# A change to a kernel

A Trainium2 kernel in raw Bass. Each change is traced through the code before it is run; then its result is given, and at the end why.

## The inputs

From the reference program:

~~~python
kernel_name = 'mk_cond_resid_d2_seqx_r2_5f345b'
_drawn_inputs = setup_inputs
def setup_inputs(seed: int=0):
    np.random.seed(seed)
    _w = jnp.asarray
    def _rec_inputs():
        import jax
        import jax.numpy as jnp
        _rk = jax.random.key(seed)
        x = -7.109e-05 + 0.9999 * jax.random.normal(jax.random.fold_in(_rk, 1), (128, 128, 1024), jnp.float32)
        _lenS = 128 - jax.random.randint(jax.random.fold_in(_rk, 7), (128,), 0, max(1, 128 // 4) + 1, jnp.int32)
        _lenS2 = 128 - jax.random.randint(jax.random.fold_in(_rk, 8), (128,), 0, max(1, 128 // 4) + 1, jnp.int32)
        itok_B_1_198 = jax.random.randint(jax.random.fold_in(_rk, 11), (128,), 1, 199, jnp.int32)
        itok_B_0_6 = jax.random.randint(jax.random.fold_in(_rk, 12), (128,), 0, 7, jnp.int32)
        return (x, itok_B_1_198, itok_B_0_6)
    x, itok_B_1_198, itok_B_0_6 = _rec_inputs()
    def _L0_cond_setup():
        import jax, jax.numpy as jnp
        import numpy as np
        B, C, T = (128, 128, 1024)
        S, D = (200, 128)
        key = jax.random.key(seed)
        k1, k2, k3 = jax.random.split(key, 3)
        x = jax.random.normal(k1, (B, C, T), dtype=jnp.float32)
        conditions = jax.random.randint(k2, (B,), 0, S, dtype=jnp.int64)
        weights = jax.random.normal(k3, (S, C, D), dtype=jnp.float32) / jnp.sqrt(jnp.float32(C))
        return {'x': x, 'conditions': conditions, 'weights': weights}
    _L0_cond_all = _L0_cond_setup()
    _L0_cond_in = {k: v for k, v in _L0_cond_all.items() if k in ('weights',)}
    del _L0_cond_all
    def _L1_cond_setup():
        import jax, jax.numpy as jnp
        import numpy as np
        B, T, D_IN, D_OUT = (16, 1024, 1024, 1024)
        N_ADAPTERS, RANK = (8, 16)
        key = jax.random.key(seed)
        k_x, k_w, k_a, k_b, k_s, k_idx = jax.random.split(key, 6)
        x = jax.random.normal(k_x, (B, T, D_IN), dtype=jnp.float32)
        W = jax.random.normal(k_w, (D_OUT, D_IN), dtype=jnp.float32) * (1.0 / np.sqrt(D_IN))
        A = jax.random.normal(k_a, (N_ADAPTERS, RANK, D_IN), dtype=jnp.float32) * 0.02
        Bm = jax.random.normal(k_b, (N_ADAPTERS, D_OUT, RANK), dtype=jnp.float32) * 0.02
        scalings = jnp.ones((N_ADAPTERS,), dtype=jnp.float32)
        adapter_idx = jax.random.randint(k_idx, (B,), 0, N_ADAPTERS, dtype=jnp.int32)
        return {'x': x, 'W': W, 'A': A, 'Bm': Bm, 'scalings': scalings, 'adapter_idx': adapter_idx}
    _L1_cond_all = _L1_cond_setup()
    _L1_cond_in = {k: v for k, v in _L1_cond_all.items() if k in ('W', 'A', 'Bm', 'scalings')}
    del _L1_cond_all
    return {'x': x, 'itok_B_1_198': itok_B_1_198, 'itok_B_0_6': itok_B_0_6, 'L0_cond_weights': _L0_cond_in['weights'], 'L1_cond_W': _L1_cond_in['W'], 'L1_cond_A': _L1_cond_in['A'], 'L1_cond_Bm': _L1_cond_in['Bm'], 'L1_cond_scalings': _L1_cond_in['scalings']}
def setup_inputs(seed=0):
    import zlib
    import numpy as np
    out = dict(_drawn_inputs(seed))
    spreads = {'L1_cond_scalings': (1.0, 0.2)}
    factors = {}
    for name, (base, spread) in spreads.items():
        noise = np.random.default_rng([zlib.crc32(name.encode()), seed]).standard_normal(out[name].shape)
        drawn = base * np.exp(spread * noise) if base else spread * noise
        out[name] = jnp.asarray(drawn.astype(out[name].dtype))
    for name, factor in factors.items():
        out[name] = (out[name] * factor).astype(out[name].dtype)
    return out
~~~

## The kernel

This version passes the check below. Parts that the changes do not touch are left out, as marked.

~~~python
from contextlib import ExitStack
import concourse.bass as bass
from concourse import mybir
F32 = mybir.dt.float32
F32R = mybir.dt.float32r
I32 = mybir.dt.int32
ALU = mybir.AluOpType
AF = mybir.ActivationFunctionType
P = 128
HALF = 512
KH = 4
NPROD = 7
def bass_cond_then_lora(nc: bass.Bass, x_t, cond, adapter, cond_w, w_t, a_t, b_t, scalings, out):
    B, _, K, C = x_t.shape
# ... lines 15 to 18 left out
    NP = B // 2
# ... lines 20 to 22 left out
    QUARTER = HALF // 2
# ... lines 24 to 28 left out
    Z11, Z22, Z12, Z21 = range(4)
    with ExitStack() as ctx:
# ... lines 31 to 34 left out
        def sem(name):
            return ctx.enter_context(nc.semaphore(name))
# ... lines 37 to 40 left out
        x_raw0 = sb("x_raw0", [P, 2, K * C], F32)
        with nc.sbuf_tensor("arena", [P, 9216], F32) as arena:
# ... lines 43 to 54 left out
        z_parts = [sb(f"z_parts{s}", [P, 2, HALF], F32R) for s in range(2)]
# ... lines 56 to 59 left out
        wc_hi = sb("wc_hi", [P, 2, D], F32R)
        wc_lo = sb("wc_lo", [P, 2, D], F32R)
        ident = sb("ident", [P, P], F32)
# ... lines 63 to 67 left out
        B11, B12, B22, B21 = (arena[:, 1024 + 2048 * q:1024 + 2048 * (q + 1)] for q in range(4))
        T1 = T2 = N4 = B11
        T3 = B12
        x_raw = (x_raw0[:, :, :], x_raw1[:, :, :])
        out_sb = [out_a[:, 0, :], out_a[:, 1, :], out_b[:, 0, :], out_b[:, 1, :]]
        def quarter(r, c):
# ... lines 74 to 79 left out
        def y_parts(n):
# ... lines 81 to 84 left out
            home, cols = {S1_: (4, 0), S2_: (4, 1), S3_: (5, 0), S4_: (5, 1)}[n]
            cols = slice(cols * QUARTER, (cols + 1) * QUARTER)
# ... lines 87 to 103 left out
        a_ps = [psum(f"a_ps{s}") for s in range(2)]
        b_ps = psum("b_ps")
        d_ps = psum("d_ps")
        c_ps = psum("c_ps")
        xa_ps = psum("xa_ps")
        out_ps = [psum(f"out_ps{h}") for h in range(2)]
        BANK = (0, 1, 0, 2, 0, 1, 0)
        OPENS = (True, True, False, True, False, False, False)
# ... lines 112 to 117 stand in the diff
        b11_loaded = [sem(f"b11_loaded{k}") for k in range(KH)]
        b21_loaded = [sem(f"b21_loaded{h}") for h in range(2)]
        b12_loaded = sem("b12_loaded")
        b22_loaded = [sem(f"b22_loaded{h}") for h in range(2)]
        b_loaded = sem("b_loaded")
        scal_loaded = sem("scal_loaded")
        b_saved = sem("b_saved")
        stored = [sem(f"stored{c}") for c in range(4)]
        zeros_set = sem("zeros_set")
        ident_ready = sem("ident_ready")
        eye_added = sem("eye_added")
        t_ready = sem("t_ready")
        w_hi_ready = sem("w_hi_ready")
        w_lo_ready = sem("w_lo_ready")
# ... lines 132 to 144 left out
        p2_added = sem("p2_added")
# ... lines 146 to 149 left out
        prod_done = sem("prod_done")
# ... lines 151 to 160 left out
        z_hi_ready = sem("z_hi_ready")
        z_lo_ready = sem("z_lo_ready")
        wc_eye_added = sem("wc_eye_added")
        wc_hi_ready = sem("wc_hi_ready")
        wc_lo_ready = sem("wc_lo_ready")
# ... lines 166 to 171 stand in the diff
            def load_x(p, slot):
                sp.dma_start(x_raw[slot], x_t[bass.ds(2 * p, 2), :, :, :].rearrange("b p k c -> p b (k c)")
                             ).then_inc(x_loaded[slot], 16)
            def pick(idx, n, p):
                return [sp.value_load(idx[0:1, bass.ds(2 * p + j, 1)], min_val=0, max_val=n - 1) for j in range(2)]
# ... lines 177 to 187 left out
            def load_b(adapters, j):
                rows = b_scratch[bass.ds(adapters[j], 1), :, :, j * HALF:j * HALF + O].rearrange("a r v o -> (a r v) o")
                for g in range(4):
                    sp.dma_start(b_sel[j][32 * g:32 * (g + 1), :].bitcast(F32), rows).then_inc(b_sel_loaded[j], 16)
            def held(value):
                return value if isinstance(value, int) else sp.snap(value)
            def store(row, c):
                h = CHUNKS[c][1]
                sp.dma_start(out[bass.ds(row, 1), :, h * HALF:(h + 1) * HALF].rearrange("b c t -> (b c) t"),
                             out_sb[c]).then_inc(stored[c], 16)
            def load_w(dst, k0, n, o0, landed):
                sp.dma_start(dst.rearrange("p (k o) -> p k o", k=n),
                             w_t[k0 * P:(k0 + n) * P, o0:o0 + HALF].rearrange("(k p) o -> p k o", p=P)
                             ).then_inc(landed, 16)
            def load_x0(s):
                j, h = s % 2, s // 2
# ... lines 204 to 209 stand in the diff
            load_x0(1)
            load_x0(2)
            load_x0(3)
            load_w(B21[:, 0:1024], KH, 2, 0, b21_loaded[0])
            load_w(B21[:, 1024:2048], KH + 2, 2, 0, b21_loaded[1])
            sp.dma_start(b_raw, b_t).then_inc(b_loaded, 16)
            sp.dma_start(scal[:, :], scalings).then_inc(scal_loaded, 16)
            sp.wait_ge(idx_loaded, 32)
# ... lines 218 to 221 left out
            load_w(B12, 0, KH, HALF, b12_loaded)
            load_wc(conds)
            for c in range(3):
                for v, ready in enumerate((b_hi_ready, b_lo_ready)):
                    sp.wait_ge(ready, c + 1)
                    sp.dma_start(b_scratch[:, :, v, c * HALF:(c + 1) * HALF].rearrange("a r o -> (a r) o"),
# ... lines 228 to 236 stand in the diff
                    conds, adapters = picks(p + 1)
                if loads_a:
                    adapters2 = pick(adapter_sb, NA, p + 2)
                row, before, before1 = held(2 * p), held(2 * p - 2), held(2 * p - 1)
                sp.wait_ge(out_diag_ready, 2 * p)
                store(before1, Z22)
                if loads_x:
                    if slot == 0:
                        sp.wait_ge(x_lo_ready, 6 * p)
                    else:
                        sp.wait_ge(y_lo_ready, 6 * i)
                    sp.wait_ge(xa_done, p + 1)
# ... lines 249 to 252 left out
                sp.wait_ge(out_cross_ready, 2 * p)
                store(before, Z12)
                store(before1, Z21)
                if loads:
                    sp.wait_ge(wc_lo_ready, p + 1)
                    load_wc(conds)
                    sp.wait_ge(lr12_done, p + 1)
                    load_b(adapters, 0)
                    sp.wait_ge(lr1_done, p + 1)
                    load_b(adapters, 1)
                sp.wait_ge(out_diag_ready, 2 * p + 1)
# ... lines 264 to 266 left out
            sp.wait_ge(wc_lo_ready, 1)
            load_wc(conds)
            sp.wait_ge(lr12_done, 1)
            load_b(adapters, 0)
            sp.wait_ge(lr1_done, 1)
# ... lines 272 to 278 stand in the diff
                step(2 * i, i, 1)
                step(2 * i + 1, i, 0)
            step(NP - 2, NP // 2 - 1, 1, loads_x=False)
            step(NP - 1, NP // 2 - 1, 0, loads_x=False, loads=False)
            sp.wait_ge(out_diag_ready, 2 * NP)
# ... lines 284 to 293 stand in the diff
                bank = (a_ps[slot], b_ps, c_ps)[BANK[s]]
                t = slice(k * C, (k + 1) * C)
                for lhs, v in ((x_hi, 0), (x_hi, 1), (x_lo, 0)):
                    mm = nc.tensor.matmul(bank[:, :], lhs[home[s]][:, t], w_parts[s][:, v, k, :],
                                          start=OPENS[s] and k == 0 and v == 0 and lhs is x_hi,
                                          stop=k == KH - 1 and lhs is x_lo, skip_group_check=True)
# ... lines 300 to 321 left out
            def final(p, c):
                j = CHUNKS[c][0]
                pe.wait_ge(z_lo_ready, 4 * p + c + 1)
                zh, zl = z_parts[c % 2][:, 0, :], z_parts[c % 2][:, 1, :]
                o = out_ps[c % 2][:, :]
                nc.tensor.matmul(o, wc_hi[:, j, :], zh, start=True, stop=False)
                nc.tensor.matmul(o, wc_hi[:, j, :], zl, start=False, stop=False)
                nc.tensor.matmul(o, wc_lo[:, j, :], zh, start=False, stop=True).then_inc(final_done, 1)
# ... lines 330 to 340 left out
            def first_pair():
# ... lines 342 to 372 left out
                for k in range(KH):
                    if k % 2 == 0:
                        pe.wait_ge(w_lo_ready, 7 + k // 2)
# ... lines 376 to 380 left out
                for bank, block in ((d_ps, 1), (b_ps, 0)):
                    for k in range(KH):
                        if k % 2 == 0:
                            pe.wait_ge(w_lo_ready, 9 + k // 2)
# ... lines 385 to 392 left out
                low_rank(a_ps[0], 1, 0)
                low_rank(a_ps[0], 1, 1).then_inc(lr1_done, 1)
            def product(s, p, slot, mid=None, second=False):
                if s == 3:
                    pe.wait_ge(y_lo_ready, 1)
# ... lines 398 to 407 stand in the diff
                    if k == 1 and mid is not None:
                        mid()
            def final_z12(p):
                pe.wait_ge(out_diag_ready, 2 * p - 1)
                final(p - 1, Z12)
# ... lines 413 to 415 left out
            def final_z11(p):
                pe.wait_ge(wc_lo_ready, p + 1)
                pe.wait_ge(out_cross_ready, 2 * p - 1)
                final(p, Z11)
            def final_z22(p):
                pe.wait_ge(out_cross_ready, 2 * p)
                final(p, Z22)
            def pair_1():
# ... lines 424 to 429 stand in the diff
                final(0, Z22)
                pe.wait_ge(z_sum_ready, 3)
                product(1, 1, 0, lambda: final_z12(1), second=True)
                pe.wait_ge(m1_ready, 2)
                product(2, 1, 0, lambda: final_z21(1), second=True)
# ... lines 435 to 446 left out
                low_rank(a_ps[1], 1, 1).then_inc(lr1_done, 1)
# ... lines 448 to 472 left out
            def even_pair(p, i, first=False):
# ... lines 474 to 502 left out
                low_rank(a_ps[0], 1, 1).then_inc(lr1_done, 1)
                product(6, p, 1, lambda: final_z11(p))
                final_z22(p)
            def odd_pair(p, i):
                pe.wait_ge(z_lo_ready, 4 * p - 4)
# ... lines 508 to 511 left out
                pe.wait_ge(p2_added, 4 * i)
# ... lines 513 to 525 left out
                low_rank(a_ps[1], 1, 1).then_inc(lr1_done, 1)
# ... lines 527 to 532 left out
            with pe.Fori(2, NP // 2) as i:
                even_pair(2 * i, i)
                odd_pair(2 * i + 1, i)
# ... lines 536 to 542 stand in the diff
                nc.scalar.copy(w_parts[s][:, 0, :, :].rearrange("p k o -> p (k o)")[:, cols], RIGHT[s][:, cols]
                               ).then_inc(w_hi_ready, 1)
# ... lines 545 to 552 left out
            def x_high(s, p, slot, nth, second=False):
                home = OWN if second else HOME
# ... lines 555 to 561 stand in the diff
                nc.scalar.copy(x_hi[home[s]][:, :], left(s, slot)).then_inc(y_hi_ready if s == 3 else x_hi_ready, 1)
            def y_high(n, p, i):
                act.wait_ge(small_done, 7 * i - 6)
                if n == A12_:
                    act.wait_ge(x_loaded[1], 16 * i)
                elif n == A22_:
                    act.wait_ge(x_loaded[0], 16 * (i + 1))
                    act.wait_ge(small_lo_ready, 4)
                else:
                    act.wait_ge(prod_done, 6 * p - 6)
                    act.wait_ge(y_sum_ready, 4 * i - 4 + {S1_: 1, S2_: 2, S4_: 3, S3_: 4}[n])
                nc.scalar.copy(y_parts(n)[0], y_raw(n)).then_inc(y_hi_ready, 1)
            def small_high(n):
                act.wait_ge(small_sum_ready, n + 1)
# ... lines 576 to 582 stand in the diff
                act.wait_ge(small_lo_ready, 4)
                act.wait_ge(m1_ready, p)
                act.wait_ge(small_done, 7 * i - 3)
                nc.scalar.copy(p2_b[:, QUARTER:HALF], c_ps[:, QUARTER:HALF]).then_inc(p2_copied, 1)
            def keep_p4(i):
                act.wait_ge(small_done, 7 * i + 1)
                nc.scalar.copy(p2_b[:, 0:QUARTER], d_ps[:, QUARTER:HALF]).then_inc(p2_copied, 1)
            def z_high(p, c, bank, first=False):
                if c == Z21 and first:
                    act.wait_ge(lr1_done, 1)
                elif c == Z21:
                    act.wait_ge(prod_done, 6 * p)
                else:
                    act.wait_ge(z_sum_ready, 3 * p + c + 1)
                if first and c in (Z11, Z22):
                    act.wait_ge(b_saved, 96)
                else:
                    act.wait_ge(final_done, 4 * p + c - 1)
                src = (m1, m5, u2, bank)[c]
                nc.scalar.copy(z_parts[c % 2][:, 0, :], src[:, :]).then_inc(z_hi_ready, 1)
            def out_copy(p, c, first=False):
                act.wait_ge(final_done, 4 * p + c + 1)
                if not first:
                    act.wait_ge(stored[c], 16 * p)
# ... lines 607 to 613 stand in the diff
                act.wait_ge(prod_done, 6 * p - 5)
                nc.scalar.copy(m1[:, :], bank[:, :]).then_inc(m1_ready, 1)
            def take_m5(p):
                act.wait_ge(prod_done, 6 * p - 4)
                nc.scalar.copy(m5[:, :], b_ps[:, :]).then_inc(m5_ready, 1)
            def take_u2(p, bank):
                act.wait_ge(prod_done, 6 * p - 3)
                nc.scalar.copy(u2[:, :], bank[:, :]).then_inc(u2_ready, 1)
            def xa_high(p, odd, first=False):
                act.wait_ge(xa_done, p + 1)
                if not first:
                    act.wait_ge(lr1_done, p)
                here = slice(odd * C, (odd + 1) * C)
                nc.scalar.copy(xa_t[0][0:64, :], xa_ps[0:64, here]).then_inc(xa_hi_ready, 1)
                nc.scalar.copy(xa_t[1][64:128, :], xa_ps[64:128, here]).then_inc(xa_hi_ready, 1)
            def wc_high(p, first=False):
                act.wait_ge(wc_eye_added, p + 1)
                if not first:
                    act.wait_ge(final_done, 4 * p)
                nc.scalar.copy(wc_hi[:, :, :], wc_raw[:, :, :]).then_inc(wc_hi_ready, 1)
            def load_b11(k):
                act.dma_start(B11[:, HALF * k:HALF * (k + 1)], w_t[k * P:(k + 1) * P, 0:HALF]
                              ).then_inc(b11_loaded[k], 16)
            def load_b1():
                adapter1 = act.value_load(adapter_sb[0:1, 1:2], min_val=0, max_val=NA - 1)
                act.wait_ge(b_saved, 96)
# ... lines 640 to 645 left out
            act.wait_ge(ident_ready, 1)
# ... lines 647 to 650 left out
            for k in range(KH):
                act.wait_ge(eye_added, k + 1)
# ... lines 653 to 661 left out
            nc.scalar.copy(m5[:, :], a_ps[0][:, :]).then_inc(m5_ready, 1)
# ... lines 663 to 668 left out
            for h in range(2):
                act.wait_ge(eye_added, 6 + 2 * h)
                w_high(5, slice(1024 * h, 1024 * (h + 1)))
            xa_high(0, 0, first=True)
            nc.scalar.copy(m1[:, :], a_ps[1][:, :]).then_inc(m1_ready, 1)
            nc.scalar.copy(u2[:, :], a_ps[1][:, :]).then_inc(u2_ready, 1)
# ... lines 675 to 691 stand in the diff
            x_high(3, 1, 0, 1, second=True)
            xa_high(1, 1)
# ... lines 694 to 716 stand in the diff
            x_high(1, 2, 1, 1)
            z_high(1, Z12, a_ps[1])
            out_copy(1, Z11)
            for n in range(4):
                small_high(n)
            def even_pair(p, i, first=False):
                bank = a_ps[0]
                z_high(p - 1, Z21, a_ps[1])
                out_copy(p - 1, Z22)
                x_high(6, p, 1, i)
                y_high(A12_, p, i)
# ... lines 728 to 735 stand in the diff
                if first:
                    take_m5(p)
                    x_high(5, p, 1, i)
# ... lines 739 to 755 left out
            def odd_pair(p, i, last=False):
# ... lines 757 to 775 left out
                z_high(p, Z12, bank)
            even_pair(2, 1, first=True)
            odd_pair(3, 1)
            with act.Fori(2, NP // 2 - 1) as i:
                even_pair(2 * i, i)
# ... lines 781 to 788 stand in the diff
                dve.wait_ge(w_hi_ready, nth)
                nc.vector.tensor_tensor(w_parts[s][:, 1, :, :].rearrange("p k o -> p (k o)")[:, cols],
                                        RIGHT[s][:, cols],
                                        w_parts[s][:, 0, :, :].rearrange("p k o -> p (k o)")[:, cols].bitcast(F32),
                                        ALU.subtract).then_inc(w_lo_ready, 1)
            def right_sum(dst, first, second):
                nc.vector.tensor_tensor(dst, first, second, ALU.subtract).then_inc(t_ready, 1)
            def x0_low(block):
                j, h = block % 2, block // 2
                dve.wait_ge(x0_hi_ready, block + 1)
                nc.vector.tensor_tensor(x_lo[FIRST[block]][:, :], x_raw0[:, j, h * HALF:(h + 1) * HALF],
                                        x_hi[FIRST[block]][:, :].bitcast(F32), ALU.subtract).then_inc(x0_lo_ready, 1)
            def b_low(c):
                src = x_sum[0][:, :] if c == 2 else b_raw[:, c * HALF:(c + 1) * HALF]
                dve.wait_ge(b_hi_ready, c + 1)
                hi, lo = b_parts(c)
                nc.vector.scalar_tensor_tensor(lo, src, scal[:, 0:1], hi.bitcast(F32), ALU.mult, ALU.subtract
                                               ).then_inc(b_lo_ready, 1)
            def x_low(s, p, slot, second=False):
                home = (OWN if second else HOME)[s]
                if s == 3:
                    dve.wait_ge(y_hi_ready, 1)
                else:
                    dve.wait_ge(x_hi_ready, 6 * p + (PLACE if second else MADE)[s] - 5)
                nc.vector.tensor_tensor(x_lo[home][:, :], left(s, slot), x_hi[home][:, :].bitcast(F32), ALU.subtract
                                        ).then_inc(y_lo_ready if s == 3 else x_lo_ready, 1)
            def y_low(n, i):
                hi, lo = y_parts(n)
                dve.wait_ge(y_hi_ready, 6 * i - 5 + n)
                nc.vector.tensor_tensor(lo, y_raw(n), hi.bitcast(F32), ALU.subtract).then_inc(y_lo_ready, 1)
# ... lines 819 to 823 left out
            def add_p1_p6(i):
                dve.wait_ge(small_done, 7 * i - 2)
                dve.wait_ge(m1_ready, 2 * i + 1)
                nc.vector.tensor_tensor(m1[:, :], d_ps[:, :], m1[:, :], ALU.add).then_inc(p2_added, 1)
                dve.wait_ge(p2_added, 4 * i - 3)
                nc.vector.tensor_tensor(m1[:, QUARTER:HALF], d_ps[:, 0:QUARTER], m1[:, QUARTER:HALF], ALU.add
                                        ).then_inc(p2_added, 1)
            def add_p6(i):
                dve.wait_ge(p2_copied, 2 * i - 1)
                nc.vector.tensor_tensor(p2_b[:, QUARTER:HALF], d_ps[:, QUARTER:HALF], p2_b[:, QUARTER:HALF], ALU.add
                                        ).then_inc(p2_added, 1)
# ... lines 835 to 840 left out
            def sum_m1(p, i):
                dve.wait_ge(prod_done, 6 * p - 5)
                dve.wait_ge(p2_copied, 2 * i)
                dve.wait_ge(p2_added, 4 * i)
                nc.vector.tensor_tensor(m1[:, :], a_ps[1][:, :], p2_b[:, :], ALU.add).then_inc(m1_ready, 1)
            def z_sum(p, c, bank, first=False, i=None):
                if c == Z11:
                    dve.wait_ge(lr11_done, p + 1)
                    dve.wait_ge(m1_ready, p + 1)
                    if i is not None:
                        dve.wait_ge(small_done, 7 * i - 1)
                        dve.wait_ge(p2_added, 4 * i - 2)
                elif c == Z22:
                    if first:
                        dve.wait_ge(lr1_done, 1)
                    else:
                        dve.wait_ge(prod_done, 6 * p - 2)
                    dve.wait_ge(m5_ready, p + 1)
                else:
                    dve.wait_ge(lr12_done, p + 1)
                    dve.wait_ge(u2_ready, p + 1)
                    if not first:
                        dve.wait_ge(prod_done, 6 * p - 1)
                acc, held = ((c_ps, m1), (bank, m5), (b_ps, u2))[c]
                nc.vector.tensor_tensor(held[:, :], acc[:, :], held[:, :], ALU.add).then_inc(z_sum_ready, 1)
            def z_low(p, c, bank):
                dve.wait_ge(z_hi_ready, 4 * p + c + 1)
                if c != Z21:
                    dve.wait_ge(z_sum_ready, 3 * p + c + 1)
                src = (m1, m5, u2, bank)[c]
                nc.vector.tensor_tensor(z_parts[c % 2][:, 1, :], src[:, :], z_parts[c % 2][:, 0, :].bitcast(F32),
                                        ALU.subtract).then_inc(z_lo_ready, 1)
            def xa_low(p, odd):
                for j, (here, there) in enumerate(((slice(0, 64), slice(64, 128)), (slice(64, 128), slice(0, 64)))):
                    dve.wait_ge(xa_hi_ready, 2 * p + j + 1)
# ... lines 876 to 881 stand in the diff
                s1, s2 = x_sum[0][:, :], x_sum[1][:, :]
                first, second = {1: (a21, a22), 2: (s1, a11), 4: (a11, a21), 5: (a12, s2)}[s]
                if s == 1:
# ... lines 885 to 891 stand in the diff
                nc.vector.tensor_tensor(left(s, slot), first, second, ALU.add if s == 1 else ALU.subtract
                                        ).then_inc(sum_ready, 1)
            def small_sum(n):
                dst, first, second = ((T1_, B12_, B11_), (T3_, B22_, B12_), (T2_, B22_, T1_), (N4_, B21_, T2_))[n]
                if n:
                    dve.wait_ge(small_sum_ready, n)
                nc.vector.tensor_tensor(dst, first, second, ALU.subtract).then_inc(small_sum_ready, 1)
# ... lines 899 to 903 left out
            def wc_low(p):
                dve.wait_ge(wc_hi_ready, p + 1)
                nc.vector.tensor_tensor(wc_lo[:, :, :], wc_raw[:, :, :], wc_hi[:, :, :].bitcast(F32), ALU.subtract
                                        ).then_inc(wc_lo_ready, 1)
            def out_copy(p, c):
# ... lines 909 to 919 stand in the diff
            w_low(3, 6, slice(1024, 2048))
# ... lines 921 to 978 stand in the diff
            x_low(1, 2, 1)
            z_low(1, Z12, a_ps[1])
# ... lines 981 to 984 left out
            def even_pair(p, i, first=False):
                bank = a_ps[0]
                z_low(p - 1, Z21, a_ps[1])
                if first:
                    small_low(2)
                    small_low(3)
                y_low(A12_, i)
# ... lines 992 to 1016 stand in the diff
                z_sum(p, Z22, bank)
                z_low(p, Z11, bank)
                add_p1_p7(i)
                z_low(p, Z22, bank)
                x_low(1, p + 1, 0)
                z_sum(p, Z12, bank)
                z_low(p, Z12, bank)
            def odd_pair(p, i, last=False):
# ... lines 1025 to 1044 left out
                z_low(p, Z12, bank)
            even_pair(2, 1, first=True)
            odd_pair(3, 1)
            with dve.Fori(2, NP // 2 - 1) as i:
                even_pair(2 * i, i)
# ... lines 1050 to 1063 stand in the diff
                s1, s2, s3, s4 = (t[:, :] for t in x_sum)
                pool.wait_ge(x_loaded[slot], 16 * (nth + 1))
                pool.wait_ge(sum_ready, 4 * p - 4)
                pool.wait_ge(x_lo_ready, 6 * p - 9)
                nc.gpsimd.tensor_tensor(s1, a21, a22, ALU.add).then_inc(sum_ready, 1)
                pool.wait_ge(sum_ready, 4 * p - 3)
                nc.gpsimd.tensor_tensor(s2, s1, a11, ALU.subtract).then_inc(sum_ready, 1)
                pool.wait_ge(x_lo_ready, 6 * p - 7)
                nc.gpsimd.tensor_tensor(s3, a11, a21, ALU.subtract).then_inc(sum_ready, 1)
                pool.wait_ge(sum_ready, 4 * p - 2)
                pool.wait_ge(x_lo_ready, 6 * p - 6)
                nc.gpsimd.tensor_tensor(s4, a12, s2, ALU.subtract).then_inc(sum_ready, 1)
            def y_sums(i, first=False):
# ... lines 1077 to 1079 left out
                pool.wait_ge(x_loaded[1], 16 * i)
                pool.wait_ge(x_loaded[0], 16 * (i + 1))
# ... lines 1082 to 1086 left out
                nc.gpsimd.tensor_tensor(s1, a21, a22, ALU.add).then_inc(y_sum_ready, 1)
                pool.wait_ge(y_sum_ready, 4 * i - 3)
                nc.gpsimd.tensor_tensor(s2, s1, a11, ALU.subtract).then_inc(y_sum_ready, 1)
                pool.wait_ge(y_sum_ready, 4 * i - 2)
                nc.gpsimd.tensor_tensor(s4, a12, s2, ALU.subtract).then_inc(y_sum_ready, 1)
                nc.gpsimd.tensor_tensor(s3, a11, a21, ALU.subtract).then_inc(y_sum_ready, 1)
# ... lines 1093 to 1097 left out
            def wc_low(p):
                pool.wait_ge(wc_hi_ready, p + 1)
                nc.gpsimd.tensor_tensor(wc_lo[:, :, :], wc_raw[:, :, :], wc_hi[:, :, :].bitcast(F32), ALU.subtract
                                        ).then_inc(wc_lo_ready, 1)
            nc.gpsimd.memset(ident[:, :], 0.0).then_inc(zeros_set, 1)
            pool.wait_ge(zeros_set, 1)
# ... lines 1104 to 1119 stand in the diff
            def odd_pair(p, i):
                left_sums(p + 1, 1, i)
                wc_low(p)
# ... lines 1123 to 1157 left out
~~~

## The check

Each version is built for the chip and then run in the instruction-level simulator with its race detector on. The run must end, and the outputs must be finite and agree with the reference within bounds. A version can fail by a data race, a semaphore race, a deadlock, NaN or inf, wrong values, a read of memory that it has not written, or a refusal by the build. The simulator fills memory that was never written with NaN and refuses most reads of bytes that still belong to an earlier tile.

## Change 1, to the kernel above

~~~diff
--- before.py
+++ after.py
@@ -112,6 +112,7 @@
         idx_loaded = sem("idx_loaded")
         x0_loaded = [sem(f"x0_loaded{s}") for s in range(4)]
         x_loaded = [sem(f"x_loaded{s}") for s in range(2)]
+        x1_loaded = [sem(f"x1_loaded{h}") for h in range(2)]
         wc_loaded = sem("wc_loaded")
         a_loaded = sem("a_loaded")
         b_sel_loaded = [sem(f"b_sel_loaded{j}") for j in range(2)]
@@ -166,6 +167,7 @@
         final_done = sem("final_done")
         out_diag_ready = sem("out_diag_ready")
         out_cross_ready = sem("out_cross_ready")
+        last_ready = [sem(f"last_ready{h}") for h in range(2)]
         block = ctx.enter_context(nc.Block())
         @block.sync
         def _(sp):
@@ -204,6 +206,10 @@
                 sp.dma_start(x_raw0[:, j, h * HALF:(h + 1) * HALF].rearrange("p (b k c) -> p b k c", b=1, k=KH),
                              x_t[j:j + 1, :, h * KH:(h + 1) * KH, :].rearrange("b p k c -> p b k c")
                              ).then_inc(x0_loaded[s], 16)
+            def load_x1(h):
+                sp.dma_start(x_raw0[:, 0:1, h * HALF:(h + 1) * HALF].rearrange("p b (k c) -> p b k c", k=KH),
+                             x_t[2:3, :, h * KH:(h + 1) * KH, :].rearrange("b p k c -> p b k c")
+                             ).then_inc(x1_loaded[h], 16)
             load_x0(0)
             sp.dma_start(adapter_sb[:, :], adapter).then_inc(idx_loaded, 16)
             sp.dma_start(cond_sb[:, :], cond).then_inc(idx_loaded, 16)
@@ -228,9 +234,12 @@
                                  b_parts(c)[v].bitcast(F32)).then_inc(b_saved, 16)
             sp.wait_ge(x0_lo_ready, 4)
             sp.wait_ge(xa_done, 1)
-            load_x(1, 0)
+            load_x1(0)
             sp.wait_ge(b_saved, 96)
             load_b(adapters, 0)
+            sp.dma_start(x_raw0[:, 1:2, :], x_t[3:4, :, :, :].rearrange("b p k c -> p b (k c)")
+                         ).then_inc(x_loaded[0], 16)
+            load_x1(1)
             def step(p, i, slot, loads_x=True, loads=True):
                 loads_a = loads and slot == 0
                 if loads:
@@ -272,7 +281,7 @@
             load_b(adapters, 1)
             sp.wait_ge(out_diag_ready, 1)
             store(0, Z11)
-            sp.wait_ge(t_ready, 4)
+            sp.wait_ge(t_ready, 6)
             load_x(2, 1)
             step(1, 0, 0)
             with sp.Fori(1, NP // 2 - 1) as i:
@@ -284,10 +293,11 @@
             store(B - 1, Z22)
             sp.wait_ge(out_cross_ready, 2 * NP - 1)
             store(B - 2, Z12)
-            sp.wait_ge(out_cross_ready, 2 * NP)
-            store(B - 1, Z21)
+            sp.wait_ge(last_ready[0], 1)
+            sp.dma_start(out[B - 1:B, :, 0:QUARTER].rearrange("b c t -> (b c) t"), out_sb[Z21][:, 0:QUARTER]
+                         ).then_inc(stored[Z21], 16)
             for c in range(4):
-                sp.wait_ge(stored[c], 16 * NP)
+                sp.wait_ge(stored[c], 16 * (NP + 1 if c == Z21 else NP))
         @block.tensor
         def _(pe):
             def product_step(s, slot, k, home):
@@ -398,10 +408,10 @@
                 else:
                     pe.wait_ge(x_lo_ready, 6 * p + (PLACE if second else MADE)[s] - 5)
                 if second:
-                    pe.wait_ge(w_lo_ready, {2: 11, 4: 12, 6: 13}.get(s, 10))
+                    pe.wait_ge(w_lo_ready, {2: 11, 4: 13, 6: 15}.get(s, 10))
                 for k in range(KH):
-                    if second and s == 6 and k == 2:
-                        pe.wait_ge(w_lo_ready, 14)
+                    if second and k == 2 and s in (2, 4, 6):
+                        pe.wait_ge(w_lo_ready, {2: 12, 4: 14, 6: 16}[s])
                     mm = product_step(s, 1 - slot, k, OWN if second else HOME)
                     if k == KH - 1:
                         mm.then_inc(small_done if s == 3 else prod_done, 1)
@@ -424,6 +434,8 @@
                 product(0, 1, 0, second=True)
                 pe.wait_ge(a_loaded, 64)
                 pe.wait_ge(x_loaded[0], 16)
+                for h in range(2):
+                    pe.wait_ge(x1_loaded[h], 16)
                 xa_product(1, 0, 1)
                 pe.wait_ge(wc_lo_ready, 1)
                 final(0, Z11)
@@ -536,7 +548,14 @@
             pe.wait_ge(out_diag_ready, 2 * NP - 1)
             final(NP - 1, Z12)
             pe.wait_ge(out_diag_ready, 2 * NP)
-            final(NP - 1, Z21)
+            for h, bank in enumerate((out_ps[1], d_ps)):
+                pe.wait_ge(z_lo_ready, 4 * NP + h)
+                cols = slice(h * QUARTER, (h + 1) * QUARTER)
+                zh, zl = z_parts[1][:, 0, cols], z_parts[1][:, 1, cols]
+                nc.tensor.matmul(bank[:, 0:QUARTER], wc_hi[:, 1, :], zh, start=True, stop=False)
+                nc.tensor.matmul(bank[:, 0:QUARTER], wc_hi[:, 1, :], zl, start=False, stop=False)
+                nc.tensor.matmul(bank[:, 0:QUARTER], wc_lo[:, 1, :], zh, start=False, stop=True
+                                 ).then_inc(final_done, 1)
         @block.scalar
         def _(act):
             def w_high(s, cols=slice(0, 2048)):
@@ -555,7 +574,9 @@
                 if not second:
                     act.wait_ge(prod_done, {0: 6 * p - 8, 1: 6 * p - 7, 2: 6 * p - 9, 4: 6 * p - 5, 5: 6 * p - 4,
                                             6: 6 * p - 6}[s])
-                if s in (0, 3, 6):
+                if second and s in (0, 3):
+                    act.wait_ge(x1_loaded[s // 3], 16)
+                elif s in (0, 3, 6):
                     act.wait_ge(x_loaded[slot], 16 * nth)
                 else:
                     act.wait_ge(sum_ready, 4 * p + {1: -3, 2: -2, 4: -1, 5: 0}[s])
@@ -576,7 +597,7 @@
                 if n == 0:
                     act.wait_ge(small_done, 1)
                 else:
-                    act.wait_ge(w_lo_ready, 14)
+                    act.wait_ge(w_lo_ready, 16)
                 raw, parts = SMALL_RIGHT[n]
                 nc.scalar.copy(parts[:, 0, :, :], raw).then_inc(small_hi_ready, 1)
             def keep_p5(p, i):
@@ -607,7 +628,7 @@
                 elif c in (Z11, Z22):
                     act.wait_ge(b_lo_ready, 3)
                 else:
-                    act.wait_ge(w_lo_ready, 12)
+                    act.wait_ge(w_lo_ready, 14)
                 nc.scalar.copy(out_sb[c], out_ps[c % 2][:, :]
                                ).then_inc(out_diag_ready if c in (Z11, Z22) else out_cross_ready, 1)
             def take_m1(p, bank):
@@ -675,17 +696,17 @@
             for h in range(2):
                 act.wait_ge(t_ready, h + 1)
                 w_high(1, slice(1024 * h, 1024 * (h + 1)))
+            x_high(0, 1, 0, 1, second=True)
             act.wait_ge(idx_loaded, 32)
             load_b1()
             wc_high(0, first=True)
-            x_high(0, 1, 0, 1, second=True)
-            x_high(1, 1, 0, 1, second=True)
-            act.wait_ge(t_ready, 3)
-            w_high(2)
-            act.wait_ge(b_saved, 96)
-            x_high(2, 1, 0, 1, second=True)
+            for h in range(2):
+                act.wait_ge(t_ready, 3 + h)
+                w_high(2, slice(1024 * h, 1024 * (h + 1)))
             z_high(0, Z11, None, first=True)
             z_high(0, Z22, None, first=True)
+            x_high(1, 1, 0, 1, second=True)
+            x_high(2, 1, 0, 1, second=True)
             act.wait_ge(z_lo_ready, 1)
             take_m1(1, a_ps[1])
             act.wait_ge(first_done, 3)
@@ -694,23 +715,24 @@
             z_high(0, Z12, None, first=True)
             out_copy(0, Z11, first=True)
             z_high(0, Z21, a_ps[0], first=True)
+            act.wait_ge(t_ready, 5)
+            w_high(4, slice(0, 1024))
             out_copy(0, Z22, first=True)
-            act.wait_ge(t_ready, 4)
-            w_high(4)
+            act.wait_ge(t_ready, 6)
+            w_high(4, slice(1024, 2048))
             take_m5(1)
             act.wait_ge(first_done, 6)
             x_high(4, 1, 0, 1, second=True)
             x_high(5, 1, 0, 1, second=True)
             wc_high(1)
             take_u2(1, a_ps[1])
-            act.wait_ge(t_ready, 5)
-            w_high(6, slice(0, 1024))
-            act.wait_ge(t_ready, 6)
-            w_high(6, slice(1024, 2048))
+            for h in range(2):
+                act.wait_ge(t_ready, 7 + h)
+                w_high(6, slice(1024 * h, 1024 * (h + 1)))
             x_high(6, 1, 0, 1, second=True)
+            z_high(1, Z11, a_ps[1])
             out_copy(0, Z12, first=True)
             out_copy(0, Z21, first=True)
-            z_high(1, Z11, a_ps[1])
             z_high(1, Z22, a_ps[1])
             x_high(2, 2, 1, 1)
             x_high(0, 2, 1, 1)
@@ -728,8 +750,12 @@
                 y_high(S1_, p, i)
                 y_high(S2_, p, i)
                 take_m1(p, bank)
-                x_high(4, p, 1, i)
-                xa_high(p, 0)
+                if first:
+                    xa_high(p, 0)
+                    x_high(4, p, 1, i)
+                else:
+                    x_high(4, p, 1, i)
+                    xa_high(p, 0)
                 y_high(S4_, p, i)
                 y_high(S3_, p, i)
                 y_high(A22_, p, i)
@@ -781,8 +807,19 @@
                 odd_pair(2 * i + 1, i)
             even_pair(NP - 2, NP // 2 - 1)
             odd_pair(NP - 1, NP // 2 - 1, last=True)
-            z_high(NP - 1, Z21, a_ps[1])
+            act.wait_ge(prod_done, 6 * NP - 6)
+            act.wait_ge(final_done, 4 * NP - 2)
+            for h in range(2):
+                cols = slice(h * QUARTER, (h + 1) * QUARTER)
+                nc.scalar.copy(z_parts[1][:, 0, cols], a_ps[1][:, cols]).then_inc(z_hi_ready, 1)
             out_copy(NP - 1, Z22)
+            out_copy(NP - 1, Z12)
+            act.wait_ge(final_done, 4 * NP + 1)
+            act.wait_ge(stored[Z21], 16 * (NP - 1))
+            nc.scalar.copy(out_sb[Z21][:, QUARTER:HALF], d_ps[:, 0:QUARTER]).then_inc(last_ready[1], 1)
+            act.wait_ge(last_ready[1], 1)
+            act.dma_start(out[B - 1:B, :, QUARTER:HALF].rearrange("b c t -> (b c) t"),
+                          out_sb[Z21][:, QUARTER:HALF]).then_inc(stored[Z21], 16)
         @block.vector
         def _(dve):
             def w_low(s, nth, cols=slice(0, 2048)):
@@ -876,6 +913,10 @@
                     nc.vector.tensor_tensor(xa_t[j][there, :], xa_ps[here, odd * C:(odd + 1) * C],
                                             xa_t[j][here, :].bitcast(F32),
                                             ALU.subtract).then_inc(xa_lo_ready, 1)
+            def add_eye(quarter, k, landed):
+                eye = quarter[:, k * HALF + k * P:k * HALF + (k + 1) * P]
+                dve.wait_ge(landed, 16)
+                nc.vector.tensor_tensor(eye, eye, ident[:, :], ALU.add).then_inc(eye_added, 1)
             def left_sum(s, p, slot):
                 a11, a12 = x_raw[slot][:, 0, 0:HALF], x_raw[slot][:, 0, HALF:2 * HALF]
                 a21, a22 = x_raw[slot][:, 1, 0:HALF], x_raw[slot][:, 1, HALF:2 * HALF]
@@ -885,7 +926,9 @@
                     dve.wait_ge(x_loaded[slot], 16)
                     if p == 1:
                         dve.wait_ge(b_lo_ready, 3)
-                elif s in (2, 5):
+                if p == 1 and s != 1:
+                    dve.wait_ge(x1_loaded[s // 5], 16)
+                if s in (2, 5):
                     dve.wait_ge(sum_ready, 4 * p - (3 if s == 2 else 2))
                 if p == 2:
                     dve.wait_ge(x_lo_ready, PLACE[s] + 1)
@@ -909,11 +952,17 @@
                 dve.wait_ge(final_done, 4 * p + c + 1)
                 dve.wait_ge(stored[c], 16 * p)
                 nc.vector.tensor_copy(out_sb[c], out_ps[c % 2][:, :]).then_inc(out_cross_ready, 1)
+            dve.wait_ge(ident_ready, 1)
+            add_eye(B11, 0, b11_loaded[0])
             x0_low(0)
-            for k in range(KH):
-                w_low(0, k + 1, slice(512 * k, 512 * (k + 1)))
-                if k == 1:
-                    x0_low(1)
+            add_eye(B11, 1, b11_loaded[1])
+            w_low(0, 1, slice(0, 512))
+            add_eye(B11, 2, b11_loaded[2])
+            w_low(0, 2, slice(512, 1024))
+            x0_low(1)
+            add_eye(B11, 3, b11_loaded[3])
+            w_low(0, 3, slice(1024, 1536))
+            w_low(0, 4, slice(1536, 2048))
             x0_low(2)
             x0_low(3)
             w_low(3, 5, slice(0, 1024))
@@ -921,58 +970,67 @@
             dve.wait_ge(b_loaded, 16)
             nc.vector.tensor_tensor(x_sum[0][:, :], b_raw[:, 0:HALF], b_raw[:, HALF:2 * HALF], ALU.subtract
                                     ).then_inc(b_diff, 1)
-            for c in range(3):
-                b_low(c)
+            b_low(0)
+            b_low(1)
+            for k in range(2):
+                add_eye(B22, k, b22_loaded[0])
+            b_low(2)
+            for k in range(2, KH):
+                add_eye(B22, k, b22_loaded[1])
             w_low(5, 7, slice(0, 1024))
             w_low(5, 8, slice(1024, 2048))
             xa_low(0, 0)
+            halves = (slice(0, 1024), slice(1024, 2048))
             dve.wait_ge(b12_loaded, 16)
-            for h in range(2):
-                cols = slice(1024 * h, 1024 * (h + 1))
+            for cols in halves:
                 right_sum(T1[:, cols], B12[:, cols], B11[:, cols])
-            for h in range(2):
-                w_low(1, 9 + h, slice(1024 * h, 1024 * (h + 1)))
-            dve.wait_ge(t_ready, 2)
-            dve.wait_ge(w_lo_ready, 10)
-            right_sum(T2, B22, T1)
+            for h, cols in enumerate(halves):
+                w_low(1, 9 + h, cols)
             wc_eye(0)
-            left_sum(1, 1, 0)
+            for h, cols in enumerate(halves):
+                dve.wait_ge(t_ready, 1 + h)
+                dve.wait_ge(w_lo_ready, 9 + h)
+                right_sum(T2[:, cols], B22[:, cols], T1[:, cols])
+            wc_low(0)
             x_low(0, 1, 0, second=True)
-            left_sum(2, 1, 0)
-            wc_low(0)
-            x_low(1, 1, 0, second=True)
+            for h, cols in enumerate(halves):
+                w_low(2, 11 + h, cols)
             z_sum(0, Z11, None, first=True)
             z_sum(0, Z22, d_ps, first=True)
+            left_sum(1, 1, 0)
             z_sum(0, Z12, None, first=True)
-            left_sum(4, 1, 0)
+            left_sum(2, 1, 0)
             z_low(0, Z11, None)
             z_low(0, Z22, None)
+            x_low(1, 1, 0, second=True)
+            right_sum(T3[:, 0:1024], B22[:, 0:1024], B12[:, 0:1024])
+            z_low(0, Z12, None)
+            x_low(2, 1, 0, second=True)
+            right_sum(T3[:, 1024:2048], B22[:, 1024:2048], B12[:, 1024:2048])
+            x_low(3, 1, 0, second=True)
+            z_low(0, Z21, a_ps[0])
+            w_low(4, 13, halves[0])
+            left_sum(4, 1, 0)
+            w_low(4, 14, halves[1])
             left_sum(5, 1, 0)
-            w_low(2, 11)
-            z_low(0, Z12, None)
-            z_low(0, Z21, a_ps[0])
-            x_low(2, 1, 0, second=True)
-            right_sum(T3, B22, B12)
-            x_low(3, 1, 0, second=True)
+            xa_low(1, 1)
+            x_low(4, 1, 0, second=True)
             wc_eye(1)
-            xa_low(1, 1)
-            w_low(4, 12)
-            x_low(4, 1, 0, second=True)
-            dve.wait_ge(t_ready, 3)
-            dve.wait_ge(w_lo_ready, 11)
-            right_sum(N4[:, 0:1024], B21[:, 0:1024], T2[:, 0:1024])
+            for h, cols in enumerate(halves):
+                dve.wait_ge(t_ready, 3 + h)
+                dve.wait_ge(w_lo_ready, 11 + h)
+                right_sum(N4[:, cols], B21[:, cols], T2[:, cols])
             x_low(5, 1, 0, second=True)
-            right_sum(N4[:, 1024:2048], B21[:, 1024:2048], T2[:, 1024:2048])
             z_sum(1, Z11, a_ps[1])
-            w_low(6, 13, slice(0, 1024))
+            w_low(6, 15, halves[0])
             x_low(6, 1, 0, second=True)
+            wc_low(1)
             z_sum(1, Z22, a_ps[1])
-            wc_low(1)
-            w_low(6, 14, slice(1024, 2048))
+            z_low(1, Z11, a_ps[1])
+            w_low(6, 16, halves[1])
+            z_low(1, Z22, a_ps[1])
             left_sum(1, 2, 1)
-            z_low(1, Z11, a_ps[1])
             left_sum(2, 2, 1)
-            z_low(1, Z22, a_ps[1])
             z_sum(1, Z12, a_ps[1])
             x_low(2, 2, 1)
             x_low(0, 2, 1)
@@ -992,25 +1050,21 @@
                 y_low(S1_, i)
                 y_low(S2_, i)
                 if first:
+                    xa_low(p, 0)
                     left_sum(4, p, 1)
                     left_sum(5, p, 1)
                 x_low(6, p, 1)
                 out_copy(p - 1, Z12)
                 x_low(4, p, 1)
-                xa_low(p, 0)
+                if not first:
+                    xa_low(p, 0)
                 y_low(S4_, i)
                 y_low(S3_, i)
                 y_low(A22_, i)
-                if first:
-                    out_copy(p - 1, Z21)
-                    x_low(5, p, 1)
-                    add_p1_p6(i)
-                    add_p6(i)
-                else:
-                    add_p1_p6(i)
-                    add_p6(i)
-                    out_copy(p - 1, Z21)
-                    x_low(5, p, 1)
+                add_p1_p6(i)
+                add_p6(i)
+                out_copy(p - 1, Z21)
+                x_low(5, p, 1)
                 x_low(2, p + 1, 0)
                 x_low(0, p + 1, 0)
                 z_sum(p, Z11, bank, i=i)
@@ -1050,14 +1104,16 @@
                 odd_pair(2 * i + 1, i)
             even_pair(NP - 2, NP // 2 - 1)
             odd_pair(NP - 1, NP // 2 - 1, last=True)
-            z_low(NP - 1, Z21, a_ps[1])
-            out_copy(NP - 1, Z12)
-            out_copy(NP - 1, Z21)
+            for h in range(2):
+                cols = slice(h * QUARTER, (h + 1) * QUARTER)
+                dve.wait_ge(z_hi_ready, 4 * NP + h)
+                nc.vector.tensor_tensor(z_parts[1][:, 1, cols], a_ps[1][:, cols], z_parts[1][:, 0, cols].bitcast(F32),
+                                        ALU.subtract).then_inc(z_lo_ready, 1)
+            dve.wait_ge(final_done, 4 * NP)
+            dve.wait_ge(stored[Z21], 16 * (NP - 1))
+            nc.vector.tensor_copy(out_sb[Z21][:, 0:QUARTER], out_ps[1][:, 0:QUARTER]).then_inc(last_ready[0], 1)
         @block.gpsimd
         def _(pool):
-            def add_eye(quarter, k):
-                eye = quarter[:, k * HALF + k * P:k * HALF + (k + 1) * P]
-                nc.gpsimd.tensor_tensor(eye, eye, ident[:, :], ALU.add).then_inc(eye_added, 1)
             def left_sums(p, slot, nth):
                 a11, a12 = x_raw[slot][:, 0, 0:HALF], x_raw[slot][:, 0, HALF:2 * HALF]
                 a21, a22 = x_raw[slot][:, 1, 0:HALF], x_raw[slot][:, 1, HALF:2 * HALF]
@@ -1104,16 +1160,11 @@
             nc.gpsimd.affine_select(out=ident[:, :], in_=ident[:, :], compare_op=ALU.not_equal, fill=1.0, base=0,
                                     pattern=[[-1, P]], channel_multiplier=1).then_inc(ident_ready, 1)
             pool.wait_ge(ident_ready, 1)
-            for k in range(KH):
-                pool.wait_ge(b11_loaded[k], 16)
-                add_eye(B11, k)
-            for k in range(KH):
-                if k % 2 == 0:
-                    pool.wait_ge(b22_loaded[k // 2], 16)
-                add_eye(B22, k)
             wc_eye(2)
             def even_pair(p, i, first=False):
                 y_sums(i, first)
+                if first:
+                    pool.wait_ge(p2_added, 3)
                 left_sums(p + 1, 0, i)
                 wc_low(p)
                 wc_eye(p + 1)
~~~

### Trace

1. Hunks in order.
 - New semaphores x1_loaded[0..1] and last_ready[0..1].
 - SP: pair 1 is loaded as x_raw0 row 0 half 0, then row 1, then row 0 half 1. `load_x(2, 1)` waits for t_ready 6. The last Z21 store is split.
 - PE: w_lo_ready thresholds, x1_loaded waits before `xa_product(1, 0, 1)`, and a last final in two halves on out_ps[1] and d_ps.
 - ACT: x_high waits, thresholds 14 and 16, pair 1 reordered, xa_high moved for `first`, split tail with its own DMA.
 - DVE: add_eye moved here from Pool, T2/T3/w2/w4 halved, pair 1 reordered, split tail.
 - Pool: eye block removed, p2_added wait added.

2. x_raw0 for pair 1. `load_x1(0)` writes `[:, 0:1, 0:512]` from `x_t[2:3, :, 0:4, :]`, `load_x1(1)` writes 512:1024 from k 4..7, and the middle DMA writes row 1 from `x_t[3:4]`. Each free size agrees (512, 512, 1024). All follow the waits x0_lo_ready 4 and xa_done 1 that guarded the whole load.

3. Does a reader miss its half? x_high s=0 waits x1_loaded[0] and s=3 waits x1_loaded[1]; s=6 reads the row guarded by x_loaded[0]. `left_sum` s=1 waits x_loaded[0]. s=2 and s=4 use `s // 5` = 0 (a11), and s=5 uses 1 (a12). `if s in (2, 5)` still waits sum_ready 1 and 2. PE waits all three. The next load into slot 0 needs x_lo_ready 6 and xa_done 2, which come after those reads. Closed.

4. Counts. w_hi/w_lo: w0 1-4, w3 5-6, w5 7-8, w1 9-10, w2 11-12, w4 13-14, w6 15-16. PE waits 11 then 12, 13 then 14, 15 then 16 for s=2,4,6; k 0,1 use columns 0:1024, the first half. t_ready: T1 1-2, T2 3-4, T3 5-6, N4 7-8. ACT waits 3+h, 5, 6, 7+h. `small_high` 16 and cross `out_copy` 14 carry the old meanings.

5. In-place right sums. T2 over T1 waits t_ready 1+h and w_lo_ready 9+h. N4 over T2 waits t_ready 3+h and w_lo_ready 11+h. T3 over B12 reads B22 after the DVE's T2. SP's t_ready 6 marks both T3 halves done. The x_raw1 placement is left out; the new threshold still means "T3 finished".

6. Eyes on DVE. `dve.wait_ge(ident_ready, 1)` comes first, and each add waits its DMA. eye_added 1-4 is B11, 5-8 is B22; ACT's k+1 and 6, 8 match. Is the DVE read after its own eye write ordered? w_low waits w_hi_ready, which ACT raises after eye_added, so a semaphore chain exists before w_low, T1 and T2 read. Could DVE block before an eye ACT needs? `x0_low(0)` precedes eye 2 and `x0_low(1)` precedes eye 4; ACT's exact placement of the x0 copies is left out, while the old DVE order (x0_low(1) after w_low 2) is compatible.

7. b_saved. ACT's explicit wait before `x_high(2)` is removed, but load_b1 and `z_high(0, Z11, first)` wait 96 earlier on ACT. `x_high(0)` now precedes load_b1's wait. Does x_hi[OWN[0]] hold parts of B? `b_parts` is left out; the old explicit wait stood only before x_high(2), and no printed line puts B in OWN[0]. No fault shown.

8. Pair 1 for a cycle. ACT: w1, x0, load_b1, wc, w2, z11, z22, x1, x2, take_m1. DVE: T1, w1, wc_eye, T2, wc_low, x0, w2, three z_sums with left sums, z_lows, x1. x_high(0) needs only x1_loaded[0], from SP before its b_saved wait. w_low 11 needs t_ready 3, already made. z_high Z11 needs z_sum_ready 1; x_high(1) needs sum_ready 1; take_m1 needs prod_done 1, from x_low(0) and w_lo_ready 10. z_high Z12 needs final_done 1 and Z21 needs 2, from z_lo 1 and 2. w_high(4) needs t_ready 5, made before z_low Z21. Later z_high(1, Z11) needs z_sum_ready 4 and final_done 3; w_low 16 follows z_low Z11 and nothing in that z_high needs it. It advances.

9. Pair 2. For `first`, xa_high and xa_low both move before s=4, so neither waits behind the other's x_high(4). DVE now uses the steady order of add_p1_p6, add_p6, Z21, x5. Pool waits p2_added 3: increments 1, 2 and 3 come from those adds, before DVE's x_low(2, 3). The inner ACT placement of keep_p5 is left out; no printed cycle appears.

10. Tail counts. z_hi_ready stands at 4NP-1, so halves give 4NP and 4NP+1; DVE and PE wait 4NP+h. final_done goes from 4NP-1 to 4NP, then 4NP+1; DVE waits 4NP, ACT 4NP+1. Both wait stored[Z21] 16(NP-1) before writing; two DMAs add 32, and SP waits 16(NP+1). SP's DMA comes after DVE observed 16(NP-1), so its increment cannot be what satisfies ACT's wait early.

11. Tail banks. out_ps[1] was freed by out_diag_ready 2NP. d_ps was last read by DVE and ACT work that precedes z_lo_ready 4NP+1. PE writes d_ps while DVE reads out_ps[1]: different banks. ACT's out_copy Z12 increments out_cross_ready to 2NP-1; DVE's earlier increments reach 2NP-2 before PE's final_z22, which precedes final_done.

12. Does a_ps[1] collide? After the first half-copy, DVE reads columns 0:256 while ACT may read 256:512 of the same bank and quadrants. The Trainium skill's PSUM page says even two reads of one bank and quadrant collide on the chip. Both accesses only read and no data depends on their order; whether this check's detector counts it is not shown. It stays the open risk.

13. Weighing. Data order, counts and queues close on the printed lines. The riskiest new access is DVE's read of `a_ps[1][:, cols]` beside ACT's second half-copy; its data is closed by `z_hi_ready, 4 * NP + h`, its bank is not. The second risk is x_high(0) ahead of b_saved. The forecast is a pass, with a bank conflict as the main alternative.

Verdict before the run: it passes the check (chance of passing: 69 in 100).

### Result

The version failed with a data race.

~~~text
PsumBankConflict: PSUM bank conflict (core 0): DVE READ(a_ps1) and the earlier Activation READ(a_ps1) both use PSUM bank 1, partitions 0-31, and nothing orders them: the earlier instruction is Activation instruction #1402 and engine DVE is only synchronized with Activation instructions through #1401.
Prior Instruction I-2495 : ACT TensorCopy out=[dt.float32r@z_parts1_set+256:[[1024, 128], [1, 256]]] in=[dt.float32@a_ps1_set+256:[[512, 128], [1, 256]]]  update:S[z_hi_ready]++1
Current Instruction I-3165 : DVE TensorTensor wait:S[z_hi_ready]>=256 out=[dt.float32r@z_parts1_set+512:[[1024, 128], [1, 256]]] in=[dt.float32@a_ps1_set:[[512, 128], [1, 256]], dt.float32@z_parts1_set:[[1024, 128], [1, 256]]] op=AluOpType.subtract  update:S[z_lo_ready]++1
~~~

## Trying a fix

Step 12 found it. With NP = 64, DVE's `z_hi_ready` >= 256 is `4 * NP + h` at h = 0; the unordered Activation #1402 is the h = 1 copy of `a_ps[1]`, columns 256 onward. DVE must wait for 257 before its first read.

~~~diff
--- before.py
+++ after.py
@@ -1107,5 +1107,5 @@
             for h in range(2):
                 cols = slice(h * QUARTER, (h + 1) * QUARTER)
-                dve.wait_ge(z_hi_ready, 4 * NP + h)
+                dve.wait_ge(z_hi_ready, 4 * NP + 1)
                 nc.vector.tensor_tensor(z_parts[1][:, 1, cols], a_ps[1][:, cols], z_parts[1][:, 0, cols].bitcast(F32),
                                         ALU.subtract).then_inc(z_lo_ready, 1)
~~~

Both ACT half-copies now finish before either DVE subtraction reads `a_ps[1]`. ACT raises 256 and 257 without waiting for those subtractions, so no cycle arises, and PE's `z_lo_ready` counts are unchanged. In the rest of the tail, DVE reads `out_ps[1]` while PE writes and ACT reads `d_ps`, which are separate banks. What remains is a later fault that the stop hid, such as an unseen use of `d_ps` or wrong values. Chance of passing: 88 in 100.

The patched version passed the check.

The run confirms that the unordered pair is gone and that no other fault stops the check; the patched version was not run on a chip. It cures the fault with only the order needed. DVE's first subtraction gives up its overlap with ACT's second half-copy, while the halved finals on PE stay. ACT's first increment now releases nobody by itself. No other printed place needs the same mending.

## Why change 1 failed

Two engines may not use one PSUM bank and quadrant unordered, even when both only read; the rule is from the Trainium skill's PSUM page. Before the change, the single copy of `z_high(NP - 1, Z21, a_ps[1])` was ACT's last read of that bank before `z_low`.

A chip would be exposed too (not run): by that page such reads raise `PSUM_COLLISION`, with mostly wrong data.

The trace in hindsight. Step 12 located the exact pair and then left it undecided: "whether this check's detector counts it is not shown". The printed check does not name bank conflicts, but the PSUM page cited in the step says that two such reads collide, so the overlap was a fault of the kernel and should have weighed against a pass. "Both accesses only read and no data depends on their order" answers a data hazard and not a bank rule.

Step 13 admitted that the bank was not closed and still forecast a pass. Step 10 already had the two counts that settle what the first signal orders. The patched version changes only which of them DVE waits for.

To carry over. When a copy out of a PSUM bank is split by columns so that another engine can start on the first part, check that the first signal also orders the remaining accesses of that bank. Disjoint columns, or reads on both sides, do not excuse the overlap.
